# A change to a kernel

A Trainium2 kernel in Tile for eight cores. Each change is traced through the code before it is run; then its result is given, and at the end why.

## The kernel

This version passes the check below. Parts that the changes do not touch are left out, as marked.

~~~python
import numpy as np
from concourse import bass, mybir
from concourse.masks import make_identity
BF = mybir.dt.bfloat16
F32 = mybir.dt.float32
A = mybir.AluOpType
F = mybir.ActivationFunctionType
X = mybir.AxisListType.X
ALL = [list(range(8))]
CORES = ("core_a", "core_b", "hbm")
LNEXP = "natural_log_exp_and_others"
TANH = "exp_and_others"
LN_EPS = 1e-5
SCALE = float(np.float32(1.0 / np.sqrt(32)))
EPS = 1e-7
MAXT = float(np.float32(1.0 - 1e-6))
MAXT2 = MAXT * MAXT
SCLIP = 40.0
WSAFE = (39.0 / SCALE) ** 2 / 128.0
TINY = 1e-30
def input_shard_spec():
    return {"x": (CORES, None), "adj": (CORES, None)}
class Order:
    def __init__(self):
        self.ops, self.last, self.readers, self.fill, self.base = [], {}, {}, [], 0.0
    def op(self, eng, dur, r, w, fn, lat=0.13, prio=None):
        i = len(self.ops)
        if prio is None:
            prio = self.base + (200.0 if eng == "T" else 0.0)
        deps = {}
        for k in r.split():
            if k in self.last:
                deps[self.last[k]] = True
            self.readers.setdefault(k, []).append(i)
        for k in w.split():
            for j in self.readers.get(k, []):
                if j != i:
                    deps.setdefault(j, self.ops[j][0] != eng)
            if k in self.last:
                deps.setdefault(self.last[k], self.ops[self.last[k]][0] != eng)
            self.readers[k] = []
            self.last[k] = i
        self.ops.append((eng, dur, fn, deps, lat, prio))
        return i
# ... lines 45 to 92 left out
        for _, _, fn in out:
            if fn is not None:
                fn()
def kernel(tc, ins, outs):
    nc = tc.nc
    V, S, T, G = nc.vector, nc.scalar, nc.tensor, nc.gpsimd
# ... lines 99 to 101 left out
    with contextlib.ExitStack() as es:
# ... lines 103 to 106 left out
        def bank(tag, shape, dt=F32):
            return pp.tile(shape, dt, name=tag, tag=tag, bufs=1)
        def nextbank(kind, n, shape, dt):
            turn[kind] += 1
            return bank(f"{kind}{turn[kind] % n}", shape, dt)
        def big(shape, dt=F32):
            return nextbank("g", 4, shape, dt)
        def sm(shape, dt=F32):
            return nextbank("s", 2, shape, dt)
        def acc(a, shape):
            return bank(f"x{a}", shape)
        cnt = [0]
        def t_(shape, dt=F32, name="t"):
            cnt[0] += 1
            return cp.tile(shape, dt, name=f"{name}_{cnt[0]}")
        tabs = []
        def table(name, after=()):
            p = S.preload_act_table_set(name)
            for i in after:
                tc.add_manual_dep(p.ins, i.ins.name, mybir.DependencyInfo(
                    mybir.DependencyClass.NoSync, mybir.DependencyReason.DATA), reason="table order")
            tabs.append(p)
        def act(*args, **kw):
            i = S.activation(*args, **kw)
            tc.add_manual_dep(i.ins, tabs[-1].ins.name, mybir.DependencyInfo(
                mybir.DependencyClass.NoSync, mybir.DependencyReason.DATA), reason="table order")
            return i
        E = mybir.EngineType
# ... lines 135 to 141 left out
        def aload(r):
            nc.sync.dma_start(out=an[r], in_=adj[:, 512 * r:512 * r + 512].rearrange("(p k) j -> p k j", p=128))
# ... lines 144 to 162 left out
        PW = 142
# ... lines 164 to 169 left out
        def bcast(dst, src, si):
            inc = cc.remote_dma_broadcast_einops(
                dst[:].rearrange("p r k f -> p r (k f)"), src.rearrange("p k f -> p (k f)"),
                remote_sem=cc.sems[si], repeat="R p f -> S p R f")
            cc.wait_inc(cc.sems[si], inc, acquire=[dst[:]])
        def nosync(i, ref):
            tc.add_manual_dep(i.ins, ref.ins.name, mybir.DependencyInfo(
                mybir.DependencyClass.NoSync, mybir.DependencyReason.DATA), reason="order")
            return i
        dum = t_([128, 256], BF, "dum")
        V.memset(dum[:], 0.5)
        def col(ap, n):
            return ap.rearrange("p (n o) -> p n o", o=1)
        def stats(xt, n):
            st = wk.tile([128, n, 6], F32, name="st")
            mv = wk.tile([128, n, 2], F32, name="mv")
            for k in range(n):
                V.bn_stats(st[:, k], xt[:, k])
            for k in range(n):
                V.bn_aggr(mv[:, k], st[:, k])
            return mv
        def centred(xt, mv, n, dt):
            xc = wk.tile([128, n, 128], dt, name="xc")
            for k in range(n):
                V.tensor_scalar(xc[:, k], xt[:, k], mv[:, k, 0:1], 0.0, A.subtract, A.max)
            return xc
        def rstd(mv, n):
            lv = wk.tile([128, n], F32, name="lv")
            act(lv[:], mv[:, :, 1], F.Ln, bias=epst[:])
            rs = wk.tile([128, n], F32, name="rs")
            return lv, rs, act(rs[:], lv[:], F.Exp, scale=-0.5)
        def transposed(h, n, dst, eng="v"):
            pt = sm([128, n, 128], BF)
            for k in range(n):
                T.transpose(pt[:, k], h[:, k], idb[:])
            if eng == "v":
                V.tensor_copy(dst[:], pt[:])
            else:
                S.copy(dst[:], pt[:])
# ... lines 209 to 262 left out
        def wload(name, shape, src):
            w = t_(shape, BF, name)
            nc.sync.dma_start(out=w[:], in_=src)
            return w
# ... lines 267 to 282 left out
        b2 = wload("b2", [128, 128], row(ins["L3_gnn_layer_bias"]).broadcast_to([128, 128]))
# ... lines 284 to 286 left out
        def atrans(r):
            for q in range(2):
                pa = big([128, 2, 4, 128], BF)
                for jj in range(2):
                    for k in range(4):
                        T.transpose(pa[:, jj, k], an[r][:, k, 2 * q + jj::4], idb[:])
                if q == 0:
                    V.tensor_copy(at[r][q], pa[:].rearrange("p j k i -> p j (k i)"))
                else:
                    S.copy(at[r][q], pa[:].rearrange("p j k i -> p j (k i)"))
        def attend(r):
            for a in range(2):
                for jk in range(4):
                    for kk in range(2):
                        k = 2 * a + kk
                        T.matmul(ac0[a][:, kk, 0:133], at[r][jk // 2][:, jk % 2, 128 * k:128 * k + 128],
                                 x0r[:, r, jk, 0:133], start=(r == 0 and jk == 0 and kk == 0),
                                 stop=(r == 7 and jk == 3), skip_group_check=True)
# ... lines 305 to 321 left out
        def true_max_attention():
            xg = x0r[:].rearrange("p r j f -> p (r j) f")
            re = cp.tile([128, 32, 4], F32, name="re")
            s32 = cp.tile([128, 32, 4], F32, name="s32")
            V.reciprocal(re[:], xg[:, :, 128:132])
            V.tensor_tensor(s32[:], xg[:, :, 134:138], xg[:, :, 138:142], A.add)
            mx = cp.tile([128, 8, 16], F32, name="mx")
            with tc.For_i(0, 8, 1) as r:
# ... lines 330 to 336 left out
                for k in range(4):
                    pen = cp.tile([128, 1, 512], F32, name="pen", tag="pen", bufs=1)
                    V.tensor_scalar(pen[:], ana[:, bass.ds(r, 1), k], 1e30, -1e30, A.mult, A.add)
                    for h in range(4):
                        tm = cp.tile([128, 4, 128], F32, name="tm", tag="tm", bufs=1)
                        V.tensor_tensor(tm[:], pen[:, 0].rearrange("p (q j) -> p j q", j=4), sb[h], A.add)
                        V.tensor_reduce(mx[:, bass.ds(r, 1), 4 * k + h], tm[:], mybir.AxisListType.XY, A.max)
            mi = cp.tile([128, 16], F32, name="mi")
            V.tensor_reduce(mi[:], mx[:].rearrange("p r c -> p c r"), X, A.max)
            mh = cp.tile([128, 2, 4, 4], BF, name="mh")
            V.tensor_copy(mh[:, 0], mi[:].rearrange("p (k h) -> p k h", k=4))
            V.tensor_tensor(mh[:, 1], mi[:].rearrange("p (k h) -> p k h", k=4), mh[:, 0], A.subtract)
            mb = cp.tile([128, 4, 512], F32, name="mb")
# ... lines 350 to 356 left out
            zero = cp.tile([128, 264], BF, name="zero")
            V.memset(zero[:], 0.0)
            xpx = cp.tile([128, 4, 33], BF, name="xpx")
# ... lines 360 to 363 left out
            with tc.For_i(0, 32, 1) as g:
                V.tensor_tensor(xpx[:, :, 0:32], xg[:, bass.ds(g, 1), 0:128].rearrange("p o (h d) -> p (o h) d", h=4),
                                re[:, bass.ds(g, 1)].rearrange("p o h -> p h o").broadcast_to([128, 4, 32]), A.mult)
                for h in range(4):
                    dd = cp.tile([128, 512], F32, name="dd", tag="dd", bufs=1)
                    V.tensor_scalar(dd[:], mb[:, h], s32[:, bass.ds(g, 1), h], -60.0 / SCALE, A.subtract, A.max)
                    pe = cp.tile([128, 512], BF, name="pe", tag="pe", bufs=1)
                    S.activation(pe[:], dd[:], F.Exp, scale=-SCALE)
                    pt = cp.tile([128, 512], BF, name="pt", tag="pt", bufs=1)
# ... lines 373 to 376 left out
            for a in range(2):
                rf = cp.tile([128, 2, 4], F32, name=f"rf{a}")
                V.reciprocal(rf[:], fa[a][:, :, :, 32])
                for kk in range(2):
                    tf = cp.tile([128, 4, 32], F32, name="tf", tag="tf", bufs=1)
# ... lines 382 to 392 left out
        TS, DS, AS = 0.2, 0.072, 0.097
        slots, marks = {}, {}
        def new(tag, shape, dt=F32):
            slots[tag] = bank(tag, shape, dt)
            return slots[tag]
        def filler(tag, n):
            if slots.get("fill") != tag:
                new(tag, [128, 512])
                slots["fill"] = tag
            for _ in range(n):
                T.matmul(slots[tag][:, 0:256], dum[:, 0:128], dum[:], start=True, stop=True, skip_group_check=True)
        def send(dst, src, si, r, w, dur=0.728):
            op("P", 0.06, r, w + "t", lambda: bcast(dst, src, si), lat=0.3)
            op("DMA", dur, w + "t", w, None, lat=0.9)
        def ln_relu(c, x, h, key, out):
            st, mv = t_([128, 6], F32, "st"), t_([128, 2], F32, "mv")
            lv, rs = t_([128, 1], F32, "lv"), t_([128, 1], F32, "rs")
            xc = t_([128, 128], BF, "xc")
            k = f"{out}_"
            op("D", 0.2, key, k + "st", lambda: V.bn_stats(st[:], x))
            op("D", 0.075, k + "st", k + "mv", lambda: V.bn_aggr(mv[:], st[:]))
            op("A", 0.19, k + "mv tab", k + "lv", lambda: S.activation(lv[:], mv[:, 1:2], F.Ln, bias=epst[:]))
            op("D", 0.196, key + " " + k + "mv", k + "xc",
               lambda: V.tensor_scalar(xc[:], x, mv[:, 0:1], 0.0, A.subtract, A.max))
            op("A", 0.094, k + "lv tab", k + "rs", lambda: S.activation(rs[:], lv[:], F.Exp, scale=-0.5))
            op("D", 0.163, k + "xc " + k + "rs", out, lambda: V.tensor_scalar(h, xc[:], rs[:], None, A.mult))
        def trans2(tag, src, dst, r, w, ev="A"):
            def go():
                pt = new(tag, [128, 2, 128], BF)
                for kk in range(2):
                    T.transpose(pt[:, kk], src[:, kk], idb[:])
            op("T", 0.15, r, "b" + tag, go, lat=TS)
            if ev == "A":
                op("A", 0.264, "b" + tag, w, lambda: S.copy(dst[:], slots[tag][:]))
            else:
                op("D", 0.198, "b" + tag, w, lambda: V.tensor_copy(dst[:], slots[tag][:]))
        def aggregate(l, a, k, tag, n, prio):
            for g in range(4):
                def go(g=g):
                    if n == 0 and g == 0:
                        new(tag, [128, 256])
                    for r in range(2 * g, 2 * g + 2):
                        T.matmul(slots[tag][:, 0:256], hr[l][k][:, r, 0], ata[:, 4 * r + k, 256 * a:256 * a + 256],
                                 start=(n == 0 and r == 0), stop=(n == 3 and r == 7), skip_group_check=True)
                i = op("T", 0.26, f"hr{l}{k}", "b" + tag, go, lat=TS, prio=prio)
                marks.setdefault(f"agg{l}{a}", i)
# ... lines 439 to 443 left out
        def layer0(c):
            a, kk = c // 2, c % 2
            ac = ac0[a][:, kk]
            rd, t1 = t_([128, 4], F32, "rd"), t_([128, 128], F32, "t1")
            op("D", 0.09, f"bx{a}", f"rd{c}", lambda: V.reciprocal(rd[:], ac[:, 128:132]))
            op("D", 0.2, f"bx{a} rd{c}", f"t1{c}", lambda: V.tensor_tensor(
                t1[:].rearrange("p (h d) -> p h d", h=4), ac[:, 0:128].rearrange("p (h d) -> p h d", h=4),
                rd[:].rearrange("p (h o) -> p h o", o=1).broadcast_to([128, 4, 32]), A.mult))
            op("D", 0.263, f"t1{c}", f"x1{c}", lambda: V.scalar_tensor_tensor(
                x1[a][:, kk], t1[:], gate[:], xf[a][:, kk], A.mult, A.add))
            ln_relu(c, x1[a][:, kk], h1[a][:, kk], f"x1{c}", f"h1{c}")
            send(hr[0][c], h1[a][:, kk:kk + 1], 1 + c, f"h1{c}", f"hr0{c}")
        for c in range(4):
            layer0(c)
        wmsgt = t_([128, 128], BF, "wmsgt")
        wiht = t_([128, 3, 128], BF, "wiht")
        whht = t_([128, 3, 128], BF, "whht")
        brs = t_([2, 512], BF, "brs")
        bmf = t_([128, 1], F32, "bmf")
        def wtrans():
            pt = new("s0", [128, 7, 128], BF)
            T.transpose(pt[:, 0], wmsg[:], idb[:])
            for g in range(3):
                T.transpose(pt[:, 1 + (g + 1) % 3], wih[:, g], idb[:])
                T.transpose(pt[:, 4 + g], whh[:, g], idb[:])
        op("T", 0.5, "", "bs0", wtrans, lat=TS)
        op("D", 0.131, "bs0 h13", "wmsgt", lambda: V.tensor_copy(wmsgt[:], slots["s0"][:, 0]))
        op("D", 0.265, "bs0 h13", "wiht", lambda: V.tensor_copy(wiht[:], slots["s0"][:, 1:4]))
        op("D", 0.198, "bs0 h13", "whht", lambda: V.tensor_copy(whht[:, 0:2], slots["s0"][:, 4:6]))
        op("D", 0.131, "bs0 h13 whht", "whht",
           lambda: V.tensor_scalar(whht[:, 2], slots["s0"][:, 6], 0.5, None, A.mult))
        op("D", 0.169, "h13", "brs", lambda: V.tensor_copy(brs[:, 0:384], brow[:, 0:384]))
        op("D", 0.102, "h13 brs", "brs", lambda: V.tensor_scalar(brs[:, 384:512], brow[:, 384:512], 0.5, None, A.mult))
        op("D", 0.07, "h13", "bmf", lambda: V.tensor_copy(bmf[:], bmsg[:]))
        def sq_cat(wt, bb, name):
            c = t_([128, 130], BF, name)
            tmp, s1 = t_([128, 128], F32, name + "t"), t_([128, 1], F32, name + "s")
            op("P", 0.4, "h13", name, lambda: G.tensor_copy(c[:, 0:128], wt))
            op("P", 0.6, "h13", name + "t", lambda: G.tensor_tensor(tmp[:], wt, bb[:], A.mult))
            op("D", 0.2, name + "t", name + "s", lambda: V.tensor_reduce(s1[:], tmp[:], X, A.add))
            op("D", DS, name + "s " + name, name, lambda: V.tensor_copy(c[:, 128:129], s1[:]))
            op("D", DS, name + "s " + name, name, lambda: V.tensor_tensor(c[:, 129:130], s1[:], c[:, 128:129], A.subtract))
            return c
# ... lines 487 to 489 left out
        def norms(bb, name):
            tmp, s1 = t_([128, 128], F32, name + "t"), t_([128, 4], F32, name)
            op("P", 0.6, "h13", name + "t", lambda: G.tensor_tensor(tmp[:], bb[:], bb[:], A.mult))
            op("D", 0.2, name + "t", name, lambda: V.tensor_reduce(s1[:, 0:1], tmp[:], X, A.add))
            op("D", DS, name, name + "1", lambda: V.tensor_scalar(s1[:, 1:2], s1[:, 0:1], 1.0, None, A.add))
            op("D", DS, name, name + "2", lambda: V.tensor_scalar(s1[:, 2:3], s1[:, 0:1], -2.0, 2.0, A.mult, A.add))
            op("D", DS, name, name + "3", lambda: V.tensor_scalar(s1[:, 3:4], s1[:, 0:1], -4.0, 4.0, A.mult, A.add))
            return s1
# ... lines 498 to 502 left out
        def own1(a):
            ht = t_([128, 2, 128], BF, "ht1")
            trans2(f"s{a}", h1[a], ht, f"h1{2 * a} h1{2 * a + 1}", f"ht1{a}")
            def mm():
                ps = new(f"g{2 + a}", [128, 2, 128])
                for kk in range(2):
                    T.matmul(ps[:, kk], ht[:, kk], wself[:], start=True, stop=True)
            i = op("T", 0.15, f"ht1{a}", f"bg{2 + a}", mm, lat=TS)
            op("D", 0.335, f"bg{2 + a} x1{2 * a} x1{2 * a + 1}", f"xs{a}",
               lambda: V.tensor_tensor(xs[a][:], slots[f"g{2 + a}"][:], x1[a][:], A.add))
            op("D", DS, f"bx{a} h13", f"rg{a}", lambda: V.tensor_scalar(rdeg[a][:], ac0[a][:, :, 132], 1.0, None, A.max))
            op("D", DS, f"rg{a}", f"rdeg{a}", lambda: V.reciprocal(rdeg[a][:], rdeg[a][:]))
            return i
        owns = [own1(a) for a in range(2)]
        od.fill.append((None, owns[1], "g3"))
        x2 = [t_([128, 2, 128], F32, "x2") for _ in range(2)]
        h2 = [t_([128, 2, 128], BF, "h2") for _ in range(2)]
        xh = [t_([128, 2, 128], F32, "xh") for _ in range(2)]
        def rows1(a):
            ag = t_([128, 256], BF, "ag1")
            for kk in range(2):
                sl = slice(128 * kk, 128 * kk + 128)
                op("D", 0.198, f"bg{a}", f"ag1{a}{kk}", lambda sl=sl: V.tensor_copy(ag[:, sl], slots[f"g{a}"][:, sl]))
            def mm(kk):
                if kk == 0:
                    new("s0", [128, 2, 128])
                T.matmul(slots["s0"][:, kk], ag[:, 128 * kk:128 * kk + 128], wneigh[:], start=True, stop=True)
            for kk in range(2):
                c = 2 * a + kk
                marks[f"pq{a}"] = op("T", 0.08, f"ag1{a}{kk}", "bs0" if kk == 0 else f"pq{a}", lambda kk=kk: mm(kk), lat=TS)
                op("D", 0.263, ("bs0" if kk == 0 else f"bs0 pq{a}") + f" rdeg{a} xs{a}", f"x2{c}",
                   lambda kk=kk: V.scalar_tensor_tensor(x2[a][:, kk], slots["s0"][:, kk], rdeg[a][:, kk:kk + 1],
                                                        xs[a][:, kk], A.mult, A.add))
                ln_relu(c, x2[a][:, kk], h2[a][:, kk], f"x2{c}", f"h2{c}")
                send(hr[1][c], h2[a][:, kk:kk + 1], 5 + c, f"h2{c}", f"hr1{c}")
            op("P", 0.62, f"h2{2 * a} h2{2 * a + 1}", f"xh{a}",
               lambda: G.tensor_tensor(xh[a][:], x2[a][:], h2[a][:], A.add))
        for a in range(2):
            rows1(a)
        op("A", 1.283, "", "tab", lambda: S.preload_act_table_set(TANH))
        GK = ["g2", "g3", "g0", "g1"]
        def own2(a):
            ht = t_([128, 2, 128], BF, "ht2")
            trans2("s1", h2[a], ht, f"h2{2 * a} h2{2 * a + 1}", f"ht2{a}")
            for kk in range(2):
                tag = GK[2 * a + kk]
                def bias(tag=tag):
                    T.matmul(new(tag, [128, 512])[:], ones2[:], brs[:], start=True, stop=True)
                def mm(tag=tag, kk=kk):
                    T.matmul(slots[tag][:, 128:512], ht[:, kk], whht[:].rearrange("p g d -> p (g d)"),
                             start=False, stop=True, skip_group_check=True)
                op("T", 0.25, "brs", "b" + tag, bias, lat=TS)
                op("T", 0.2, f"ht2{a} whht", "b" + tag, mm, lat=TS)
# ... lines 556 to 561 left out
        x3 = [t_([128, 2, 128], F32, "x3") for _ in range(2)]
        def gru(a):
            ag, mt = t_([128, 256], BF, "ag2"), t_([128, 2, 128], BF, "mt")
            trz, vv, uu = t_([128, 2, 256], BF, "trz"), t_([128, 2, 128], F32, "vv"), t_([128, 2, 128], F32, "uu")
            nn, bz, bh = t_([128, 2, 128], BF, "nn"), t_([128, 2, 128], BF, "bz"), t_([128, 2, 128], BF, "bh")
            xa, mm_ = t_([128, 2, 128], F32, "xa"), t_([128, 2, 128], BF, "mm")
            for kk in range(2):
                sl = slice(128 * kk, 128 * kk + 128)
                op("D", 0.198, f"bx{a}", f"ag2{a}{kk}", lambda sl=sl: V.tensor_copy(ag[:, sl], slots[f"x{a}"][:, sl]))
            def one(kk):
                tag, c, sl = GK[2 * a + kk], 2 * a + kk, slice(128 * kk, 128 * kk + 128)
                op("T", 0.06, f"ag2{a}{kk} wmsgt", f"bs{kk}",
                   lambda: T.matmul(new(f"s{kk}", [128, 128])[:], wmsgt[:], ag[:, sl], start=True, stop=True), lat=TS)
                if kk == 0:
                    op("D", 0.258, f"bs{kk} bmf", f"mt{c}",
                       lambda: V.tensor_scalar(mt[:, kk], slots[f"s{kk}"][:], bmf[:], 0.0, A.add, A.max))
                else:
                    op("A", 0.251, f"bs{kk} bmf", f"mt{c}",
                       lambda: S.activation(mt[:, kk], slots[f"s{kk}"][:], F.Relu, bias=bmf[:]))
                op("T", 0.25, f"mt{c} wiht", "b" + tag, lambda: T.matmul(
                    slots[tag][:, 0:384], mt[:, kk], wiht[:].rearrange("p g d -> p (g d)"), start=False, stop=True,
                    skip_group_check=True), lat=TS)
                op("A", 0.264, f"b{tag} tab", f"trz{c}",
                   lambda: S.activation(trz[:, kk], slots[tag][:, 128:384], F.Tanh, scale=0.5))
                op("D", 0.202, f"b{tag} trz{c}", f"uu{c}", lambda: V.scalar_tensor_tensor(
                    uu[:, kk], trz[:, kk, 0:128], 1.0, slots[tag][:, 384:512], A.add, A.mult))
                op("D", 0.202, f"b{tag} uu{c}", f"vv{c}",
                   lambda: V.tensor_tensor(vv[:, kk], uu[:, kk], slots[tag][:, 0:128], A.add))
                op("A", 0.19, f"vv{c} tab", f"nn{c}", lambda: S.activation(nn[:, kk], vv[:, kk], F.Tanh))
                op("D", 0.1, f"trz{c}", f"bz{c}",
                   lambda: V.tensor_scalar(bz[:, kk], trz[:, kk, 128:256], -0.5, 0.5, A.mult, A.add))
                op("P", 0.35, f"bz{c} h2{c}", f"bh{c}",
                   lambda: G.tensor_tensor(bh[:, kk], bz[:, kk], h2[a][:, kk], A.mult))
                op("P", 0.383, f"bh{c} xh{a}", f"xa{c}",
                   lambda: G.tensor_tensor(xa[:, kk], xh[a][:, kk], bh[:, kk], A.subtract))
                op("D", 0.135, f"bz{c} nn{c}", f"mm{c}",
                   lambda: V.tensor_tensor(mm_[:, kk], bz[:, kk], nn[:, kk], A.mult))
                op("D", 0.202, f"mm{c} xa{c}", f"x3{c}",
                   lambda: V.tensor_tensor(x3[a][:, kk], mm_[:, kk], xa[:, kk], A.add))
            for kk in range(2):
                one(kk)
        for a in range(2):
            gru(a)
        op("A", 1.283, "", "tab", lambda: S.preload_act_table_set(LNEXP))
        def sq2(shape=2, name="q"):
            return t_([128, shape] if isinstance(shape, int) else [128] + shape, F32, name)
        class Small:
            def __init__(self, p):
                self.p = p
            def k(self, names):
                return " ".join(self.p + n if not n.startswith("=") else n[1:] for n in names.split())
            def d(self, r, w, fn, dur=DS):
                op("D", dur, self.k(r), self.k(w), fn)
            def a(self, r, w, out, in_, f, dur=AS, **kw):
                op("A", dur, self.k(r) + " tab", self.k(w), lambda: S.activation(out, in_, f, **kw))
        def mobius(s, rn, dot, y, yk, e, w=2):
            d2, A0, A1 = sq2(w), sq2(w), sq2(w)
            p, q, m2, qq = sq2(w), sq2(w), sq2(w), sq2(w)
            ss, dc0, pr, h, cu, cb = sq2(w), sq2(w), sq2(w), sq2(w), sq2(w), sq2(w)
            s.d("rn dot", "d2", lambda: V.scalar_tensor_tensor(d2[:], dot[:], 2.0, rn[:], A.mult, A.mult))
            s.d(f"d2 ={yk}1", "A0", lambda: V.tensor_scalar(A0[:], d2[:], y[:, 1:2], None, A.add))
            s.d(f"d2 ={yk}1", "A1", lambda: V.tensor_scalar(A1[:], d2[:], -1.0, y[:, 1:2], A.mult, A.add))
            s.d("e A1", "m2", lambda: V.tensor_tensor(m2[:], e[:], A1[:], A.mult))
            s.d("e", "q", lambda: V.tensor_scalar(q[:], e[:], 1.0, None, A.add))
            s.d("e", "p", lambda: V.tensor_scalar(p[:], e[:], -1.0, 1.0, A.mult, A.add))
            s.d(f"m2 e ={yk}2", "ss", lambda: V.scalar_tensor_tensor(ss[:], m2[:], y[:, 2:3], e[:], A.add, A.mult), 0.1)
            s.d("q", "qq", lambda: V.tensor_tensor(qq[:], q[:], q[:], A.mult))
            s.d("ss A0", "dc0", lambda: V.tensor_tensor(dc0[:], ss[:], A0[:], A.add))
            s.d("p rn", "pr", lambda: V.tensor_tensor(pr[:], p[:], rn[:], A.mult))
            s.d("m2 A0", "h", lambda: V.tensor_tensor(h[:], m2[:], A0[:], A.add))
            s.d("h pr", "cu", lambda: V.tensor_tensor(cu[:], h[:], pr[:], A.mult))
            s.d("e", "cb", lambda: V.tensor_scalar(cb[:], e[:], 4.0, None, A.mult))
            return d2, p, qq, dc0, cu, cb
        s3, pcs, ppb, pps = sq2(4), sq2(4), sq2(4), []
        def early(a):
            s = Small(f"e{a}_")
            st, mv = t_([128, 2, 6], F32, "st3"), t_([128, 2, 2], F32, "mv3")
            z3, ht = t_([128, 2, 128], BF, "z3"), t_([128, 2, 128], BF, "ht3")
            lv, rv, rs = sq2(), sq2(), sq2()
            sz, su, ub = sq2(), sq2(), sq2()
            junk = [t_([128, 128], BF, "junk") for _ in range(2)]
            for kk in range(2):
                c = 2 * a + kk
                op("D", 0.202, f"x3{c}", f"st3{c}", lambda kk=kk: V.bn_stats(st[:, kk], x3[a][:, kk]))
                op("D", 0.075, f"st3{c}", f"mv3{c}", lambda kk=kk: V.bn_aggr(mv[:, kk], st[:, kk]))
                op("D", 0.196, f"mv3{c} x3{c}", f"z3{c}", lambda kk=kk: V.tensor_scalar(
                    z3[:, kk], x3[a][:, kk], mv[:, kk, 0:1], 0.0, A.subtract, A.max))
            c0, c1 = f"{2 * a}", f"{2 * a + 1}"
            trans2("s0", z3, ht, f"z3{c0} z3{c1}", f"ht3{a}", "D")
            def mm():
                pu = new(f"x{a}", [128, 2, 256])
                for kk in range(2):
                    T.matmul(pu[:, kk, 0:130], ht[:, kk], ecat[:], start=True, stop=True)
            op("T", 0.2, f"ht3{a} ecat", f"bx{a}", mm, lat=TS)
            for kk in range(2):
                op("A", 0.29, f"z3{2 * a + kk}", f"sz{2 * a + kk}", lambda kk=kk: S.activation(
                    junk[0][:], z3[:, kk], F.Square, accum_out=sz[:, kk:kk + 1]))
            op("A", 0.19, f"mv3{c0} mv3{c1} tab", s.k("lv"), lambda: S.activation(lv[:], mv[:, :, 1], F.Ln, bias=epst[:]))
            s.a("lv", "rv", rv[:], lv[:], F.Exp, scale=-1.0)
            pu = lambda: slots[f"x{a}"]
            for kk in range(2):
                op("A", 0.26, f"bx{a}", f"su{2 * a + kk}", lambda kk=kk: S.activation(
                    junk[1][:], pu()[:, kk, 0:128], F.Square, accum_out=su[:, kk:kk + 1]))
            op("D", DS, f"bx{a}", s.k("dot"), lambda: V.tensor_reduce(ub[:], pu()[:, :, 128:130], X, A.add))
            n2 = s3[:, 2 * a:2 * a + 2]
            op("D", DS, f"sz{c0} sz{c1} " + s.k("rv"), s.k("s3"), lambda: V.tensor_tensor(n2, sz[:], rv[:], A.mult))
            fc, lf, lm, n3, lc3, rsz, at3, al = sq2([2, 2]), sq2([2, 2]), sq2(), sq2(), sq2(), sq2(), sq2(), sq2()
            lz = sq2()
            s.d("s3", "fc", lambda: V.tensor_scalar(fc[:, 0], n2, EPS * EPS, MAXT2, A.max, A.min))
            s.d("s3 fc", "fd", lambda: V.tensor_scalar(fc[:, 1], n2, EPS * EPS, None, A.max))
            s.a("fc fd", "lf", lf[:], fc[:], F.Ln)
            s.a("fc", "lm", lm[:], fc[:, 0], F.Ln, scale=-1.0, bias=1.0)
            s.a("lf", "n3", n3[:], lf[:, 0], F.Exp, scale=0.5)
            s.a("n3", "lc3", lc3[:], n3[:], F.Ln, bias=1.0)
# ... lines 676 to 693 left out
            s.d("qq dc0", "dc", lambda: V.scalar_tensor_tensor(l4i[:, 3], qq[:], EPS, dc0[:], A.mult, A.max))
            s.d("qq pg =y1", "sg", lambda: V.scalar_tensor_tensor(sg[:], qq[:], y1[:, 0:1], pg[:], A.mult, A.add), 0.1)
            ey = sq2()
            s.d("e =y13", "ey", lambda: V.tensor_scalar(ey[:], e[:], y1[:, 3:4], None, A.mult))
            s.d("dc sg", "i0", lambda: V.scalar_tensor_tensor(l4i[:, 0], l4i[:, 3], EPS * EPS, sg[:], A.mult, A.max))
            s.d("dc i0", "i1", lambda: V.scalar_tensor_tensor(l4i[:, 1], l4i[:, 3], MAXT2, l4i[:, 0], A.mult, A.min))
            s.d("dc ey", "i2", lambda: V.scalar_tensor_tensor(l4i[:, 2], l4i[:, 3], 1.0 - MAXT2, ey[:], A.mult, A.max))
            s.a("dc i0 i1 i2", "l4", l4[:], l4i[:], F.Ln)
            bts, ovs = [], []
            for kk in range(2):
                bt, ov = t_([128, 128], F32, "bt"), t_([128, 128], F32, "ov")
                if kk == 0:
                    op("A", 0.293, s.k("cb"), s.k(f"bt{kk}"),
                       lambda bt=bt, kk=kk: S.activation(bt[:], b1[:], F.Copy, scale=cb[:, kk:kk + 1]))
                else:
                    op("P", 0.574, s.k("cb"), s.k(f"bt{kk}"),
                       lambda bt=bt, kk=kk: G.tensor_scalar(bt[:], b1[:], cb[:, kk:kk + 1], None, A.mult))
                op("D", 0.263, s.k(f"cu bt{kk} =bx{a}"), s.k(f"ov{kk}"),
                   lambda bt=bt, ov=ov, kk=kk: V.scalar_tensor_tensor(
                       ov[:], pu()[:, kk, 0:128], cu[:, kk:kk + 1], bt[:], A.mult, A.add))
                ovs.append(ov)
            ln2, lk, lo, no, lc, k1, kf0, kf = [sq2() for _ in range(8)]
# ... lines 716 to 727 left out
                    op("D", 0.196, s.k(f"kf ov{kk}"), f"lh{c}", lambda lh=lh, kk=kk: V.tensor_scalar(
                        lh[:, 0], ovs[kk][:], kf[:, kk:kk + 1], None, A.mult))
# ... lines 730 to 734 left out
            def mm2():
                pl = new("s1", [128, 2, 256])
                for kk in range(2):
                    T.matmul(pl[:, kk, 0:130], ht[:, kk], tcat[:], start=True, stop=True)
            marks[f"pl{a}"] = op("T", 0.2, f"ht3{a} tcat", "bs1", mm2, lat=TS)
            pcp = t_([128, 2, 130], F32, "pcp")
            pc, pb = pcs[:, 2 * a:2 * a + 2], ppb[:, 2 * a:2 * a + 2]
            for kk in range(2):
                op("A", 0.253, "bs1 " + s.k("rs"), s.k(f"pcp{kk}"), lambda kk=kk: S.activation(
                    pcp[:, kk], slots["s1"][:, kk, 0:130], F.Copy, scale=rs[:, kk:kk + 1]))
                op("A", 0.29, s.k(f"pcp{kk}"), s.k(f"pc{kk}"), lambda kk=kk: S.activation(
                    junk[1][:], pcp[:, kk, 0:128], F.Square, accum_out=pc[:, kk:kk + 1]))
            s.d("pcp0 pcp1", "pb", lambda: V.tensor_reduce(pb, pcp[:, :, 128:130], X, A.add))
            pps.append(pcp)
        def post():
            s = Small("p_")
            n2, pc, pb = s3, pcs, ppb
            sa, sb, qb = sq2(4), sq2(4), sq2(4)
            wt = t_([128, 4, 128], F32, "wt")
            la, na, rna, ea, q, p, r, pr, t, dl, nn2 = [sq2(4) for _ in range(11)]
            junk, jn2 = t_([128, 128], BF, "junk"), t_([128, 128], F32, "jn2")
            both = lambda n: " ".join(f"e{a}_{n}{kk}" for a in range(2) for kk in range(2))
            def half(a):
                tag = f"g{2 + a}"
                acc_ = lambda: slots[tag]
                pq = lambda: slots[f"s{a}"]
                sq, ag = t_([128, 256], BF, "sqa"), t_([128, 256], BF, "ag3")
                op("A", 0.27, "b" + tag, f"sqa{a}", lambda: S.activation(sq[:], acc_()[:, 0:256], F.Square))
                op("D", 0.33, "b" + tag, f"ag3{a}", lambda: V.tensor_copy(ag[:], acc_()[:, 0:256]))
                def mmn():
                    if a == 0:
                        new("g0", [128, 4])
                    for kk in range(2):
                        c = 2 * a + kk
                        T.matmul(slots["g0"][:, c:c + 1], sq[:, 128 * kk:128 * kk + 128], onec[:], start=True, stop=True)
                op("T", 0.1, f"sqa{a}", "bg0", mmn, lat=TS)
                def mmq():
                    pq = new(f"s{a}", [128, 2, 256])
                    for kk in range(2):
                        T.matmul(pq[:, kk, 0:130], ag[:, 128 * kk:128 * kk + 128], bcat[:], start=True, stop=True)
                op("T", 0.2, f"ag3{a}", f"bs{a}", mmq, lat=TS)
                for kk in range(2):
                    c = 2 * a + kk
                    op("A", 0.26, f"bs{a}", f"sa{c}", lambda kk=kk, c=c: S.activation(
                        junk[:], pq()[:, kk, 0:128], F.Square, accum_out=sa[:, c:c + 1]))
                    op("D", 0.263, f"bs{a} e{a}_pcp{kk}", f"sb{c}", lambda kk=kk, c=c: V.scalar_tensor_tensor(
                        jn2[:], pq()[:, kk, 0:128], 2.0, pps[a][:, kk, 0:128], A.mult, A.mult, accum_out=sb[:, c:c + 1]))
                op("D", DS, f"bs{a}", f"qb{a}", lambda: V.tensor_reduce(
                    qb[:, 2 * a:2 * a + 2], pq()[:, :, 128:130], X, A.add))
            for a in range(2):
                half(a)
            op("A", 0.19, "bg0 tab", s.k("la"), lambda: S.activation(la[:], slots["g0"][:], F.Ln, bias=tiny[:]))
            s.a("la", "na", na[:], la[:], F.Exp, scale=0.5)
            s.a("la", "rna", rna[:], la[:], F.Exp, scale=-0.5)
            s.a("na", "ea", ea[:], na[:], F.Exp, scale=-2.0)
            s.d("ea", "aq", lambda: V.tensor_scalar(q[:], ea[:], 1.0, None, A.add))
            s.d("ea", "ap", lambda: V.tensor_scalar(p[:], ea[:], -1.0, 1.0, A.mult, A.add))
            s.d("aq", "ar", lambda: V.reciprocal(r[:], q[:]))
            s.d("ap rna", "apr", lambda: V.tensor_tensor(pr[:], p[:], rna[:], A.mult))
            s.d("ap ar", "at", lambda: V.tensor_tensor(t[:], p[:], r[:], A.mult))
            s.d("apr ar", "dl", lambda: V.tensor_tensor(dl[:], pr[:], r[:], A.mult))
# ... lines 796 to 806 left out
            s.d("fat frn", "ga", lambda: V.scalar_tensor_tensor(ga[:], at[:], -2.0, rnc[:], A.mult, A.mult))
            w1, w2, w3, sw = [sq2(4) for _ in range(4)]
            s.d("dl =sa0 =sa1 =sa2 =sa3", "w1", lambda: V.tensor_tensor(w1[:], dl[:], sa[:], A.mult))
            s.d("w1 =sb0 =sb1 =sb2 =sb3", "w2", lambda: V.tensor_tensor(w2[:], w1[:], sb[:], A.add))
            s.d("w2 dl", "w3", lambda: V.tensor_tensor(w3[:], w2[:], dl[:], A.mult))
            op("D", DS, s.k("w3") + " " + both("pc"), s.k("w4"), lambda: V.tensor_tensor(w3[:], w3[:], pc[:], A.add))
            s.d("w4", "sw", lambda: V.tensor_scalar(sw[:], w3[:], 0.0, None, A.max))
            for c in range(4):
                a, kk = c // 2, c % 2
                op("D", 0.263, f"bs{a} e{a}_pcp{kk} " + s.k("dl"), f"wt{c}", lambda a=a, kk=kk, c=c: V.scalar_tensor_tensor(
                    wt[:, c], slots[f"s{a}"][:, kk, 0:128], dl[:, c:c + 1], pps[a][:, kk, 0:128], A.mult, A.add))
            wb0, wb = sq2(4), sq2(4)
            s.d("=qb0 =qb1 dl", "wb0", lambda: V.tensor_tensor(wb0[:], qb[:], dl[:], A.mult))
            s.d("wb0 =e0_pb =e1_pb", "dot", lambda: V.tensor_tensor(wb[:], wb0[:], pb[:], A.add))
            lw, nw, rnw, ev, e = [sq2(4) for _ in range(5)]
            s.a("sw", "lw", lw[:], sw[:], F.Ln, dur=0.19, bias=tiny[:])
            s.a("lw", "nw", nw[:], lw[:], F.Exp, scale=0.5)
            s.a("lw", "rn", rnw[:], lw[:], F.Exp, scale=-0.5)
            s.d("nw ga", "ev", lambda: V.tensor_tensor(ev[:], nw[:], ga[:], A.mult))
            s.a("ev", "e", e[:], ev[:], F.Exp)
            _, p, qq, dc0, cu, cb = mobius(s, rnw, wb, y2, "y2", e, 4)
            dc, rdc, cu2, cb2 = [sq2(4) for _ in range(4)]
            s.d("qq dc0", "dc", lambda: V.scalar_tensor_tensor(dc[:], qq[:], EPS, dc0[:], A.mult, A.max))
            s.d("dc", "rdc", lambda: V.reciprocal(rdc[:], dc[:]))
            s.d("rdc cu", "cu2", lambda: V.tensor_tensor(cu2[:], cu[:], rdc[:], A.mult))
            s.d("rdc cb", "cb2", lambda: V.tensor_tensor(cb2[:], cb[:], rdc[:], A.mult))
            for a in range(2):
                od.base = 3.0 * (1 - a)
                x4 = t_([128, 2, 128], BF, "x4")
                for kk in range(2):
                    c = 2 * a + kk
                    t4 = t_([128, 128], F32, "t4")
                    op("D", 0.263, s.k("cu2") + f" wt{c} x3{c}", f"t4{c}", lambda t4=t4, a=a, kk=kk, c=c: V.scalar_tensor_tensor(
                        t4[:], wt[:, c], cu2[:, c:c + 1], x3[a][:, kk], A.mult, A.add))
                    if a == 0:
                        op("D", 0.263, s.k("cb2") + f" t4{c}", f"x4{c}", lambda t4=t4, x4=x4, kk=kk, c=c: V.scalar_tensor_tensor(
                            x4[:, kk], b2[:], cb2[:, c:c + 1], t4[:], A.mult, A.add))
                    else:
                        bt = t_([128, 128], F32, "bt")
                        op("A", 0.293, s.k("cb2"), f"tb{c}", lambda bt=bt, c=c: S.activation(
                            bt[:], b2[:], F.Copy, scale=cb2[:, c:c + 1]))
                        op("D", 0.2, f"t4{c} tb{c}", f"x4{c}", lambda t4=t4, bt=bt, x4=x4, kk=kk: V.tensor_tensor(
                            x4[:, kk], t4[:], bt[:], A.add))
                send(hr[3][a], x4[:], 13 + a, f"x4{2 * a} x4{2 * a + 1}", f"hr3{a}", 1.456)
                op("Q", 1.6, f"hr3{a}", f"out{a}", lambda a=a: nc.sync.dma_start(
                    out=out.rearrange("(r p k) d -> p r k d", p=128, k=4)[:, :, 2 * a:2 * a + 2], in_=hr[3][a][:]))
        for a in range(2):
            od.base = 1.0 * (1 - a)
            early(a)
# ... lines 856 to 865 left out
~~~

## The check

Each version is built for the chip and then run in the instruction-level simulator with its race detector on. The run must end, and the outputs must be finite and agree with the reference within bounds. A version can fail by a data race, a semaphore race, a deadlock, NaN or inf, wrong values, a read of memory that it has not written, or a refusal by the build. The simulator fills memory that was never written with NaN and refuses most reads of bytes that still belong to an earlier tile. Tile gives a tile its slot at its first write; tiles of one tag take their slots in the order in which the code first writes them, while other ready work may be reordered; a deadlock over slots is found when the kernel is built. The race detector takes semaphore waits and drains, with what follows from them, as order. Queue order serves between TensorE's matmuls and transposes, except in the row-tile case below; on another engine it does not order a compute instruction's write after an earlier compute instruction's read, whatever the distance. It also counts as data races, when nothing orders them, two engines on one PSUM bank and 32-partition quadrant, reads included; two matmuls from different row tiles of one tiling mode into one bank and quadrant; and two Pool instructions in which different Q7 cores both read or both write the same 16 partitions, the cores being counted from each operand's start partition. A wait on an engine's compute instruction covers its earlier compute instructions. Most reads of SBUF or PSUM bytes last written under another tensor's name are refused, padding included.

## Change 1, to the kernel above

~~~diff
--- before.py
+++ after.py
@@ -518,6 +518,9 @@
         x2 = [t_([128, 2, 128], F32, "x2") for _ in range(2)]
         h2 = [t_([128, 2, 128], BF, "h2") for _ in range(2)]
         xh = [t_([128, 2, 128], F32, "xh") for _ in range(2)]
+        hq = [None, t_([128, 2, 128], F32, "hq")]
+        twos = t_([128, 128], F32, "twos")
+        op("P", 0.1, "h10", "twos", lambda: G.memset(twos[:], 2.0))
         def rows1(a):
             ag = t_([128, 256], BF, "ag1")
             for kk in range(2):
@@ -537,6 +540,9 @@
                 send(hr[1][c], h2[a][:, kk:kk + 1], 5 + c, f"h2{c}", f"hr1{c}")
             op("P", 0.62, f"h2{2 * a} h2{2 * a + 1}", f"xh{a}",
                lambda: G.tensor_tensor(xh[a][:], x2[a][:], h2[a][:], A.add))
+            if a == 1:
+                op("P", 0.9, f"h2{2 * a} h2{2 * a + 1}", f"hq{a}",
+                   lambda: G.tensor_scalar(hq[a][:], h2[a][:], 0.5, 0.5, A.mult, A.add))
         for a in range(2):
             rows1(a)
         op("A", 1.283, "", "tab", lambda: S.preload_act_table_set(TANH))
@@ -600,9 +606,50 @@
                    lambda: V.tensor_tensor(x3[a][:, kk], mm_[:, kk], xa[:, kk], A.add))
             for kk in range(2):
                 one(kk)
-        for a in range(2):
-            gru(a)
+        def gru_exp(a):
+            ag, mt = t_([128, 256], BF, "ag2"), t_([128, 2, 128], BF, "mt")
+            eg = t_([128, 2, 256], F32, "eg")
+            en, uu, b2z, xa = [t_([128, 2, 128], F32, "gru") for _ in range(4)]
+            dg, dn, mm_, vv, bh = eg, en, en, uu, xa
+            for kk in range(2):
+                sl = slice(128 * kk, 128 * kk + 128)
+                op("D", 0.198, f"bx{a}", f"ag2{a}{kk}", lambda sl=sl: V.tensor_copy(ag[:, sl], slots[f"x{a}"][:, sl]))
+            def one(kk):
+                tag, c, sl = GK[2 * a + kk], 2 * a + kk, slice(128 * kk, 128 * kk + 128)
+                gt = lambda g: slots[tag][:, 128 * g:128 * g + 128]
+                op("T", 0.06, f"ag2{a}{kk} wmsgt", f"bs{kk}",
+                   lambda: T.matmul(new(f"s{kk}", [128, 128])[:], wmsgt[:], ag[:, sl], start=True, stop=True), lat=TS)
+                if kk == 0:
+                    op("D", 0.258, f"bs{kk} bmf", f"mt{c}",
+                       lambda: V.tensor_scalar(mt[:, kk], slots[f"s{kk}"][:], bmf[:], 0.0, A.add, A.max))
+                else:
+                    op("A", 0.251, f"bs{kk} bmf", f"mt{c}",
+                       lambda: S.activation(mt[:, kk], slots[f"s{kk}"][:], F.Relu, bias=bmf[:]))
+                op("T", 0.25, f"mt{c} wiht", "b" + tag, lambda: T.matmul(
+                    slots[tag][:, 0:384], mt[:, kk], wiht[:].rearrange("p g d -> p (g d)"), start=False, stop=True,
+                    skip_group_check=True), lat=TS)
+                op("A", 0.2, f"b{tag} tab", f"er{c}", lambda: S.activation(eg[:, kk, 0:128], gt(1), F.Exp, scale=-1.0))
+                op("A", 0.2, f"b{tag} tab", f"ez{c}", lambda: S.activation(eg[:, kk, 128:256], gt(2), F.Exp))
+                op("D", 0.2, f"er{c} ez{c}", f"dg{c}", lambda: V.tensor_scalar(dg[:, kk], eg[:, kk], 1.0, None, A.add))
+                op("D", 0.202, f"b{tag} dg{c}", f"uu{c}",
+                   lambda: V.tensor_tensor(uu[:, kk], gt(3), dg[:, kk, 0:128], A.divide))
+                op("D", 0.202, f"b{tag} uu{c}", f"vv{c}", lambda: V.scalar_tensor_tensor(
+                    vv[:, kk], uu[:, kk], 2.0, gt(0), A.mult, A.add))
+                op("A", 0.19, f"vv{c} tab", f"en{c}", lambda: S.activation(en[:, kk], vv[:, kk], F.Exp, scale=-2.0))
+                op("D", 0.2, f"dg{c} twos", f"bz{c}",
+                   lambda: V.tensor_tensor(b2z[:, kk], twos[:], dg[:, kk, 128:256], A.divide))
+                op("P", 0.383, f"bz{c} hq{a}", f"bh{c}", lambda: G.tensor_tensor(bh[:, kk], b2z[:, kk], hq[a][:, kk], A.mult))
+                op("P", 0.383, f"bh{c} xh{a}", f"xa{c}",
+                   lambda: G.tensor_tensor(xa[:, kk], xh[a][:, kk], bh[:, kk], A.subtract))
+                op("D", 0.15, f"en{c}", f"dn{c}", lambda: V.tensor_scalar(dn[:, kk], en[:, kk], 1.0, None, A.add))
+                op("D", 0.2, f"bz{c} dn{c}", f"mm{c}", lambda: V.tensor_tensor(mm_[:, kk], b2z[:, kk], dn[:, kk], A.divide))
+                op("D", 0.202, f"mm{c} xa{c}", f"x3{c}",
+                   lambda: V.tensor_tensor(x3[a][:, kk], mm_[:, kk], xa[:, kk], A.add))
+            for kk in range(2):
+                one(kk)
+        gru(0)
         op("A", 1.283, "", "tab", lambda: S.preload_act_table_set(LNEXP))
+        gru_exp(1)
         def sq2(shape=2, name="q"):
             return t_([128, shape] if isinstance(shape, int) else [128] + shape, F32, name)
         class Small:
@@ -632,6 +679,7 @@
             s.d("h pr", "cu", lambda: V.tensor_tensor(cu[:], h[:], pr[:], A.mult))
             s.d("e", "cb", lambda: V.tensor_scalar(cb[:], e[:], 4.0, None, A.mult))
             return d2, p, qq, dc0, cu, cb
+        scr = [[t_([128, 128], F32, "scr") for _ in range(2)] for _ in range(4)]
         s3, pcs, ppb, pps = sq2(4), sq2(4), sq2(4), []
         def early(a):
             s = Small(f"e{a}_")
@@ -639,7 +687,7 @@
             z3, ht = t_([128, 2, 128], BF, "z3"), t_([128, 2, 128], BF, "ht3")
             lv, rv, rs = sq2(), sq2(), sq2()
             sz, su, ub = sq2(), sq2(), sq2()
-            junk = [t_([128, 128], BF, "junk") for _ in range(2)]
+            junk = [t_([128, 128], BF, "junk") for _ in range(4)]
             for kk in range(2):
                 c = 2 * a + kk
                 op("D", 0.202, f"x3{c}", f"st3{c}", lambda kk=kk: V.bn_stats(st[:, kk], x3[a][:, kk]))
@@ -655,13 +703,13 @@
             op("T", 0.2, f"ht3{a} ecat", f"bx{a}", mm, lat=TS)
             for kk in range(2):
                 op("A", 0.29, f"z3{2 * a + kk}", f"sz{2 * a + kk}", lambda kk=kk: S.activation(
-                    junk[0][:], z3[:, kk], F.Square, accum_out=sz[:, kk:kk + 1]))
+                    junk[kk][:], z3[:, kk], F.Square, accum_out=sz[:, kk:kk + 1]))
             op("A", 0.19, f"mv3{c0} mv3{c1} tab", s.k("lv"), lambda: S.activation(lv[:], mv[:, :, 1], F.Ln, bias=epst[:]))
             s.a("lv", "rv", rv[:], lv[:], F.Exp, scale=-1.0)
             pu = lambda: slots[f"x{a}"]
             for kk in range(2):
                 op("A", 0.26, f"bx{a}", f"su{2 * a + kk}", lambda kk=kk: S.activation(
-                    junk[1][:], pu()[:, kk, 0:128], F.Square, accum_out=su[:, kk:kk + 1]))
+                    junk[2 + kk][:], pu()[:, kk, 0:128], F.Square, accum_out=su[:, kk:kk + 1]))
             op("D", DS, f"bx{a}", s.k("dot"), lambda: V.tensor_reduce(ub[:], pu()[:, :, 128:130], X, A.add))
             n2 = s3[:, 2 * a:2 * a + 2]
             op("D", DS, f"sz{c0} sz{c1} " + s.k("rv"), s.k("s3"), lambda: V.tensor_tensor(n2, sz[:], rv[:], A.mult))
@@ -701,7 +749,7 @@
             s.a("dc i0 i1 i2", "l4", l4[:], l4i[:], F.Ln)
             bts, ovs = [], []
             for kk in range(2):
-                bt, ov = t_([128, 128], F32, "bt"), t_([128, 128], F32, "ov")
+                bt, ov = scr[2 * a + kk]
                 if kk == 0:
                     op("A", 0.293, s.k("cb"), s.k(f"bt{kk}"),
                        lambda bt=bt, kk=kk: S.activation(bt[:], b1[:], F.Copy, scale=cb[:, kk:kk + 1]))
@@ -743,7 +791,7 @@
                 op("A", 0.253, "bs1 " + s.k("rs"), s.k(f"pcp{kk}"), lambda kk=kk: S.activation(
                     pcp[:, kk], slots["s1"][:, kk, 0:130], F.Copy, scale=rs[:, kk:kk + 1]))
                 op("A", 0.29, s.k(f"pcp{kk}"), s.k(f"pc{kk}"), lambda kk=kk: S.activation(
-                    junk[1][:], pcp[:, kk, 0:128], F.Square, accum_out=pc[:, kk:kk + 1]))
+                    junk[kk][:], pcp[:, kk, 0:128], F.Square, accum_out=pc[:, kk:kk + 1]))
             s.d("pcp0 pcp1", "pb", lambda: V.tensor_reduce(pb, pcp[:, :, 128:130], X, A.add))
             pps.append(pcp)
         def post():
@@ -752,7 +800,7 @@
             sa, sb, qb = sq2(4), sq2(4), sq2(4)
             wt = t_([128, 4, 128], F32, "wt")
             la, na, rna, ea, q, p, r, pr, t, dl, nn2 = [sq2(4) for _ in range(11)]
-            junk, jn2 = t_([128, 128], BF, "junk"), t_([128, 128], F32, "jn2")
+            pqs = [t_([128, 2, 130], F32, "pqs") for _ in range(2)]
             both = lambda n: " ".join(f"e{a}_{n}{kk}" for a in range(2) for kk in range(2))
             def half(a):
                 tag = f"g{2 + a}"
@@ -773,14 +821,17 @@
                     for kk in range(2):
                         T.matmul(pq[:, kk, 0:130], ag[:, 128 * kk:128 * kk + 128], bcat[:], start=True, stop=True)
                 op("T", 0.2, f"ag3{a}", f"bs{a}", mmq, lat=TS)
+                op("A" if a == 0 else "D", 0.35, f"bs{a}", f"pq{a}", lambda: (S.copy if a == 0 else V.tensor_copy)(
+                    pqs[a][:], pq()[:, :, 0:130]))
                 for kk in range(2):
                     c = 2 * a + kk
-                    op("A", 0.26, f"bs{a}", f"sa{c}", lambda kk=kk, c=c: S.activation(
-                        junk[:], pq()[:, kk, 0:128], F.Square, accum_out=sa[:, c:c + 1]))
-                    op("D", 0.263, f"bs{a} e{a}_pcp{kk}", f"sb{c}", lambda kk=kk, c=c: V.scalar_tensor_tensor(
-                        jn2[:], pq()[:, kk, 0:128], 2.0, pps[a][:, kk, 0:128], A.mult, A.mult, accum_out=sb[:, c:c + 1]))
-                op("D", DS, f"bs{a}", f"qb{a}", lambda: V.tensor_reduce(
-                    qb[:, 2 * a:2 * a + 2], pq()[:, :, 128:130], X, A.add))
+                    j1, j2 = t_([128, 128], BF, "junk"), t_([128, 128], F32, "jn2")
+                    op("A", 0.25, f"pq{a}", f"sa{c}", lambda kk=kk, c=c, j1=j1: S.activation(
+                        j1[:], pqs[a][:, kk, 0:128], F.Square, accum_out=sa[:, c:c + 1]))
+                    op("D", 0.263, f"pq{a} e{a}_pcp{kk}", f"sb{c}", lambda kk=kk, c=c, j2=j2: V.scalar_tensor_tensor(
+                        j2[:], pqs[a][:, kk, 0:128], 2.0, pps[a][:, kk, 0:128], A.mult, A.mult, accum_out=sb[:, c:c + 1]))
+                op("D", DS, f"pq{a}", f"qb{a}", lambda: V.tensor_reduce(
+                    qb[:, 2 * a:2 * a + 2], pqs[a][:, :, 128:130], X, A.add))
             for a in range(2):
                 half(a)
             op("A", 0.19, "bg0 tab", s.k("la"), lambda: S.activation(la[:], slots["g0"][:], F.Ln, bias=tiny[:]))
@@ -813,8 +864,8 @@
             s.d("w4", "sw", lambda: V.tensor_scalar(sw[:], w3[:], 0.0, None, A.max))
             for c in range(4):
                 a, kk = c // 2, c % 2
-                op("D", 0.263, f"bs{a} e{a}_pcp{kk} " + s.k("dl"), f"wt{c}", lambda a=a, kk=kk, c=c: V.scalar_tensor_tensor(
-                    wt[:, c], slots[f"s{a}"][:, kk, 0:128], dl[:, c:c + 1], pps[a][:, kk, 0:128], A.mult, A.add))
+                op("D", 0.263, f"pq{a} e{a}_pcp{kk} " + s.k("dl"), f"wt{c}", lambda a=a, kk=kk, c=c: V.scalar_tensor_tensor(
+                    wt[:, c], pqs[a][:, kk, 0:128], dl[:, c:c + 1], pps[a][:, kk, 0:128], A.mult, A.add))
             wb0, wb = sq2(4), sq2(4)
             s.d("=qb0 =qb1 dl", "wb0", lambda: V.tensor_tensor(wb0[:], qb[:], dl[:], A.mult))
             s.d("wb0 =e0_pb =e1_pb", "dot", lambda: V.tensor_tensor(wb[:], wb0[:], pb[:], A.add))
@@ -825,28 +876,25 @@
             s.d("nw ga", "ev", lambda: V.tensor_tensor(ev[:], nw[:], ga[:], A.mult))
             s.a("ev", "e", e[:], ev[:], F.Exp)
             _, p, qq, dc0, cu, cb = mobius(s, rnw, wb, y2, "y2", e, 4)
-            dc, rdc, cu2, cb2 = [sq2(4) for _ in range(4)]
+            dc, rdc = sq2(4), sq2(4)
             s.d("qq dc0", "dc", lambda: V.scalar_tensor_tensor(dc[:], qq[:], EPS, dc0[:], A.mult, A.max))
             s.d("dc", "rdc", lambda: V.reciprocal(rdc[:], dc[:]))
-            s.d("rdc cu", "cu2", lambda: V.tensor_tensor(cu2[:], cu[:], rdc[:], A.mult))
-            s.d("rdc cb", "cb2", lambda: V.tensor_tensor(cb2[:], cb[:], rdc[:], A.mult))
             for a in range(2):
                 od.base = 3.0 * (1 - a)
                 x4 = t_([128, 2, 128], BF, "x4")
                 for kk in range(2):
                     c = 2 * a + kk
-                    t4 = t_([128, 128], F32, "t4")
-                    op("D", 0.263, s.k("cu2") + f" wt{c} x3{c}", f"t4{c}", lambda t4=t4, a=a, kk=kk, c=c: V.scalar_tensor_tensor(
-                        t4[:], wt[:, c], cu2[:, c:c + 1], x3[a][:, kk], A.mult, A.add))
-                    if a == 0:
-                        op("D", 0.263, s.k("cb2") + f" t4{c}", f"x4{c}", lambda t4=t4, x4=x4, kk=kk, c=c: V.scalar_tensor_tensor(
-                            x4[:, kk], b2[:], cb2[:, c:c + 1], t4[:], A.mult, A.add))
+                    bt, ov = scr[c]
+                    if c < 3:
+                        op("A", 0.293, s.k("cb"), f"tb{c}", lambda bt=bt, c=c: S.activation(
+                            bt[:], b2[:], F.Copy, scale=cb[:, c:c + 1]))
                     else:
-                        bt = t_([128, 128], F32, "bt")
-                        op("A", 0.293, s.k("cb2"), f"tb{c}", lambda bt=bt, c=c: S.activation(
-                            bt[:], b2[:], F.Copy, scale=cb2[:, c:c + 1]))
-                        op("D", 0.2, f"t4{c} tb{c}", f"x4{c}", lambda t4=t4, bt=bt, x4=x4, kk=kk: V.tensor_tensor(
-                            x4[:, kk], t4[:], bt[:], A.add))
+                        op("P", 0.574, s.k("cb"), f"tb{c}", lambda bt=bt, c=c: G.tensor_scalar(
+                            bt[:], b2[:], cb[:, c:c + 1], None, A.mult))
+                    op("D", 0.263, s.k("cu") + f" wt{c} tb{c}", f"ov{c}", lambda bt=bt, ov=ov, c=c: V.scalar_tensor_tensor(
+                        ov[:], wt[:, c], cu[:, c:c + 1], bt[:], A.mult, A.add))
+                    op("D", 0.263, s.k("rdc") + f" ov{c} x3{c}", f"x4{c}", lambda a=a, ov=ov, x4=x4, kk=kk, c=c:
+                       V.scalar_tensor_tensor(x4[:, kk], ov[:], rdc[:, c:c + 1], x3[a][:, kk], A.mult, A.add))
                 send(hr[3][a], x4[:], 13 + a, f"x4{2 * a} x4{2 * a + 1}", f"hr3{a}", 1.456)
                 op("Q", 1.6, f"hr3{a}", f"out{a}", lambda a=a: nc.sync.dma_start(
                     out=out.rearrange("(r p k) d -> p r k d", p=128, k=4)[:, :, 2 * a:2 * a + 2], in_=hr[3][a][:]))
~~~

### Trace

**Step 1, the diff in order.**
- `rows1` region: new `hq` [128,2,128] F32 for a=1, `twos` [128,128] F32 with a Pool memset, and a Pool `tensor_scalar` writing `hq[1]`.
- `gru(1)` becomes `gru_exp(1)` after the LNEXP load, using buffers `eg`, `en`, `uu`, `b2z`, `xa`, banks s0/s1 and gate banks g0/g1.
- `scr`: eight [128,128] F32 tiles, used as `bt, ov` in `early` and again in `post`.
- `junk` grows from 2 to 4 tiles in `early`. In `post`, `junk`/`jn2` become one pair per c.
- `pqs`: SBUF copies of banks s0/s1. The readers `sa`, `sb`, `qb`, `wt` move onto them.
- Tail: `cu2`/`cb2` are removed. `ov = wt*cu + bt`, then `x4 = ov*rdc + x3`.

**Step 2, GRU algebra.** The old form is bz = 0.5 - 0.5·tanh(z/2) = 1/(1+e^z), call it u. Then x3 = u·n + (x2 + h2) - u·h2.
New: `eg[...,128:256]` = e^z, dg adds 1, and `twos`/dg gives b2z = 2u. With hq = 0.5·h2 + 0.5, bh = 2u·hq = u·h2 + u. With dn = 1 + e^(-2v), b2z/dn = u(1 + tanh v). The sum is u·n + u + xh - u·h2 - u, which is the old x3.
Reset gate: `whht[:, 2]` carries 0.5, so gt(3) = 0.5·hn. Old: (tanh(r/2)+1)·0.5·hn = sigmoid(r)·hn. New: 0.5·hn/(1+e^-r), then times 2.0 plus gt(0). Equal.
Gate columns: old `slots[tag][:, 128:384]` holds r and z, matching gt(1) and gt(2). Old column 0:128 is the input part of n, matching gt(0).

**Step 3, aliases.** `dg = eg`, `dn = mm_ = en`, `vv = uu`, `bh = xa`. Does a later writer destroy something still needed? For kk=0 (c=2): er and ez fill both halves; dg rewrites [128,256] in place under keys `er2 ez2`; uu and bz read dg. vv overwrites uu after key `uu2`. en reads vv, dn rewrites en, mm rewrites dn, x3 reads mm. bh writes xa and the subtraction reads it through key `bh2`. For kk=1 every slice is the other half of the tile. Each in-place operation has identical input and output positions, and the waits come from tile accesses. No value is lost.

**Step 4, first writers.** `twos` is written by `G.memset` under key `twos`, and bz names `twos`. `hq[1]` is written when a == 1 and bh names `hq{a}`, a=1. `hq[0]` is None, and `gru(0)` does not use it. `eg` is fully written before dg reads it: 0:128 by er, 128:256 by ez. All reads have a writer.

**Step 5, tables.** The LNEXP operation writes key `tab` after all `gru(0)` readers of `tab`. The exps of `gru_exp` read the new `tab`. `mt` for kk=1 is Relu without `tab`; the Trainium skill's "ScalarE: Activation LUTs" lists relu as filler present in every set, so either table serves. Exp belongs to `natural_log_exp_and_others`.

**Step 6, PSUM.** On bank g0 for c=2: the TensorE gate matmul, then ScalarE er and ez, then VectorE uu and vv. uu waits for dg, which waits for er and ez, so no ScalarE read overlaps a VectorE read. Each of uu and vv takes one PSUM input (gt(3) or gt(0)) with the other in SBUF, within the limit of one PSUM tensor input that the skill's "PSUM — Partial Sum Buffer" gives. Pool touches only SBUF tiles, `hq`, `xa`, `b2z`, `xh`, `h2`, `twos` and `bt` among them.
Bank s{kk}: the new matmul writes key `bs{kk}` after `gru(0)`'s `mt` readers, so the earlier tile can be released before the new first write. No slot cycle appears.

**Step 7, overflow.** Can e^(-r), e^z or e^(-2v) become inf? Tanh was bounded; Exp exceeds fp32 at arguments above about 88, so v below -44 would do it. There is no clamp. `ag2` is a neighbour sum, not divided by `rdeg`, so sizes depend on adjacency density and weights, which the page does not print. An inf in dg or dn would give 0 after division, so the results would stay right, but an inf on the way could fail the check. This stays open as a data-dependent risk.

**Step 8, `scr` reuse.** `early(a)` writes scr[2a+kk] and reads ov into `lh`. `post` writes scr[c] with no shared key. Can `tb{c}` be emitted before an early reader? `tb{c}` needs `p_cb`, from `e`, `ev` and `ga`/`nw`, which come through `la` and `bg0` from the aggregates in g2/g3. Those aggregates need the broadcasts of all `lh` parts. The early reads shown therefore come first, and the tile dependences wait for them. Unpacking: scr[c] is a list of two tiles, giving `bt, ov`. Some readers of `ovs` are in left-out lines.

**Step 9, `pqs`.** In `half(a)` the copy's lambda takes `a` from the function's parameter, so late evaluation is safe. Shapes: [128,2,130] from `pq()[:, :, 0:130]`, exactly the columns `mmq` writes. `S.copy` serves a=0 and `V.tensor_copy` a=1, F32 to F32. Key `pq{a}` also exists in `rows1`; its later write only adds dependences on older readers. `sa` (ScalarE) and `sb` (VectorE) read SBUF together, which is no bank matter. `j1`/`j2` are bound as defaults.

**Step 10, tail.** Old: wt·cu·rdc + x3 + b2·cb·rdc. New: (wt·cu + b2·cb)·rdc + x3. Same. Tiles c=0..2 use ScalarE and c=3 uses Pool with a [128,1] F32 scalar, the form `early` already has. `cu` and `cb` have width 4, so c:c+1 is valid up to c=3. The x4 lambda binds `ov`, `x4`, `kk`, `c` and `a`.

**Step 11, `junk` and partitions.** `junk[kk]` is written twice by ScalarE, and the tile dependences cover it. All operands start at partition 0, so two-input VectorE operations share a quadrant and the Pool core split is constant. Net SBUF growth is a few KiB per partition; the total cannot be formed.

**Step 12, weighing.** Order, banks, first writes and algebra close. The riskiest new access is the rewrite of `scr[c]` in `post`, closed by `s.k("cb")` on `tb{c}`, whose chain runs through every `lh` broadcast. What remains is an inf in the unclamped Exp, possible but not shown, and after it the builder's view of `A.divide` on VectorE. A pass is expected.

Verdict before the run: it passes the check (chance of passing: 77 in 100).

### Result

The version produced NaN or inf.

~~~text
concourse.bass_interp.WorkerFailure: Worker process crashed during simulation: 1 (exit code 1), 2 (exit code 1), 3 (exit code 1), 4 (exit code 1), 5 (exit code 1), 6 (exit code 1), 7 (exit code 1), 8 (exit code 1)
Worker 1 raised bass_rust.NonfiniteError: dt.float32@g0_1267_set+128:[[512, 128], [1, 128]]_acted has 7 nonfinite elements, 0.042724609375%
(The other workers' errors are in this exception's `raised`, and on stderr.)
~~~

## Why change 1 failed

Another version passed the same check. Against the failing version (the hunks that bear on the fault; 3 others are left out):

~~~diff
--- before.py
+++ after.py
@@ -606,50 +600,9 @@
                    lambda: V.tensor_tensor(x3[a][:, kk], mm_[:, kk], xa[:, kk], A.add))
             for kk in range(2):
                 one(kk)
-        def gru_exp(a):
-            ag, mt = t_([128, 256], BF, "ag2"), t_([128, 2, 128], BF, "mt")
-            eg = t_([128, 2, 256], F32, "eg")
-            en, uu, b2z, xa = [t_([128, 2, 128], F32, "gru") for _ in range(4)]
-            dg, dn, mm_, vv, bh = eg, en, en, uu, xa
-            for kk in range(2):
-                sl = slice(128 * kk, 128 * kk + 128)
-                op("D", 0.198, f"bx{a}", f"ag2{a}{kk}", lambda sl=sl: V.tensor_copy(ag[:, sl], slots[f"x{a}"][:, sl]))
-            def one(kk):
-                tag, c, sl = GK[2 * a + kk], 2 * a + kk, slice(128 * kk, 128 * kk + 128)
-                gt = lambda g: slots[tag][:, 128 * g:128 * g + 128]
-                op("T", 0.06, f"ag2{a}{kk} wmsgt", f"bs{kk}",
-                   lambda: T.matmul(new(f"s{kk}", [128, 128])[:], wmsgt[:], ag[:, sl], start=True, stop=True), lat=TS)
-                if kk == 0:
-                    op("D", 0.258, f"bs{kk} bmf", f"mt{c}",
-                       lambda: V.tensor_scalar(mt[:, kk], slots[f"s{kk}"][:], bmf[:], 0.0, A.add, A.max))
-                else:
-                    op("A", 0.251, f"bs{kk} bmf", f"mt{c}",
-                       lambda: S.activation(mt[:, kk], slots[f"s{kk}"][:], F.Relu, bias=bmf[:]))
-                op("T", 0.25, f"mt{c} wiht", "b" + tag, lambda: T.matmul(
-                    slots[tag][:, 0:384], mt[:, kk], wiht[:].rearrange("p g d -> p (g d)"), start=False, stop=True,
-                    skip_group_check=True), lat=TS)
-                op("A", 0.2, f"b{tag} tab", f"er{c}", lambda: S.activation(eg[:, kk, 0:128], gt(1), F.Exp, scale=-1.0))
-                op("A", 0.2, f"b{tag} tab", f"ez{c}", lambda: S.activation(eg[:, kk, 128:256], gt(2), F.Exp))
-                op("D", 0.2, f"er{c} ez{c}", f"dg{c}", lambda: V.tensor_scalar(dg[:, kk], eg[:, kk], 1.0, None, A.add))
-                op("D", 0.202, f"b{tag} dg{c}", f"uu{c}",
-                   lambda: V.tensor_tensor(uu[:, kk], gt(3), dg[:, kk, 0:128], A.divide))
-                op("D", 0.202, f"b{tag} uu{c}", f"vv{c}", lambda: V.scalar_tensor_tensor(
-                    vv[:, kk], uu[:, kk], 2.0, gt(0), A.mult, A.add))
-                op("A", 0.19, f"vv{c} tab", f"en{c}", lambda: S.activation(en[:, kk], vv[:, kk], F.Exp, scale=-2.0))
-                op("D", 0.2, f"dg{c} twos", f"bz{c}",
-                   lambda: V.tensor_tensor(b2z[:, kk], twos[:], dg[:, kk, 128:256], A.divide))
-                op("P", 0.383, f"bz{c} hq{a}", f"bh{c}", lambda: G.tensor_tensor(bh[:, kk], b2z[:, kk], hq[a][:, kk], A.mult))
-                op("P", 0.383, f"bh{c} xh{a}", f"xa{c}",
-                   lambda: G.tensor_tensor(xa[:, kk], xh[a][:, kk], bh[:, kk], A.subtract))
-                op("D", 0.15, f"en{c}", f"dn{c}", lambda: V.tensor_scalar(dn[:, kk], en[:, kk], 1.0, None, A.add))
-                op("D", 0.2, f"bz{c} dn{c}", f"mm{c}", lambda: V.tensor_tensor(mm_[:, kk], b2z[:, kk], dn[:, kk], A.divide))
-                op("D", 0.202, f"mm{c} xa{c}", f"x3{c}",
-                   lambda: V.tensor_tensor(x3[a][:, kk], mm_[:, kk], xa[:, kk], A.add))
-            for kk in range(2):
-                one(kk)
-        gru(0)
+        for a in range(2):
+            gru(a)
         op("A", 1.283, "", "tab", lambda: S.preload_act_table_set(LNEXP))
-        gru_exp(1)
         def sq2(shape=2, name="q"):
             return t_([128, shape] if isinstance(shape, int) else [128] + shape, F32, name)
         class Small:
~~~

The message names a float32 view of tag g0 at offset 128, 128 rows of 128 columns, marked `acted`. `GK[2]` is "g0", so this is c=2, and `gt(1)` is `slots[tag][:, 128:256]`. Only one activation takes that view: `S.activation(eg[:, kk, 0:128], gt(1), F.Exp, scale=-1.0)`. Seven of 16384 elements are 0.0427 percent, as printed. Exp leaves the fp32 range above about 88.7, so likely r was below about -88.7 in those seven (the values are not shown).

Such sizes have a source in the code. `ag2` copies a sum over 4096 nodes of nonnegative `h2`, never multiplied by `rdeg`, and it passes through `wmsgt`, Relu and `wiht` into the gate bank.

The rule that decides comes from the message: a nonfinite activation result stops the run, even one used only on the way. The hunk of the repair printed above removes `gru_exp` and runs `gru(a)` for both, where `F.Tanh, scale=0.5` is bounded by 1 for any r. That cures the overflow and not just the report.

With finite gates, IEEE arithmetic carries the inf to the right limit: `dg` is inf and `gt(3)` over it is 0, as sigmoid times hn would be. The ScalarE page has exp(+Inf) give +Inf; division by inf on VectorE is stated nowhere (not run). If VectorE divides as IEEE does, this inf would end in a correct zero and only the checker would object; that is inferred.

The trace in hindsight. Step 7 reached the right place and did not finish it. It wrote "There is no clamp" and "an inf on the way could fail the check", then left the matter "open as a data-dependent risk", and step 12 forecast a pass. It assumed, without estimating, that gate values stay under 88. The printed code gives no adjacency density or weights, but it did give reason to expect large sums: `aload` slices the columns of `adj` by `512 * r` for eight r, so up to 4096 nodes feed each sum; `h2` comes out of `ln_relu` nonnegative; `ag` takes `slots[f"x{a}"]` with no `rdeg`; two matmuls follow. The a=1 half has two blocks, so 32768 elements per gate on each core and 262144 over eight cores, and one preactivation past the limit among them is enough to stop the run.

Step 7 also worked a threshold only for `en` (v below -44); the exponential that failed is `er`, with r below about -88. Step 2 proved the forms equal in exact arithmetic only, and did not compare the range of tanh with that of Exp.

To carry over. When a bounded function such as Tanh is rewritten through an unclamped Exp, bound its argument from the sums that feed it, and count an inf in an intermediate as a failure of this check even where a later division would turn it into 0.
